# Post-norm transformer layer with rotary grouped-query attention and gated feed-forward

A Trainium2 kernel in raw Bass, and a series of changes to it. Each change is traced through the code, then its result is given.

Python first fills five instruction queues, one per engine, and each wait names a semaphore and a count already recorded when the wait is queued. Query and key projections are rotated, split into three bf16 parts and gathered into `Qt` and `Kt`; `maxima` finds row maxima through two `PSA` slots, and `turn_max` puts their negatives into three extra contraction rows, so that `scores` already has the maximum subtracted. ACT takes the exponential into eight `Pb` buffers, `weigh` accumulates numerators and denominators in `PV`, ACT copies them to `pvs`, SP moves numerators to `AT` and denominators to DRAM, and Pool multiplies `AT` by the reciprocals. `out_project`, a normalisation, the gated feed-forward over four blocks of 512 rows and a second normalisation follow. Semaphores alone order the engines and DMAs; the feed-forward buffers reuse the columns of `A` and `Bn`.

## The inputs

The reference program's inputs, by name, type and shape:

~~~text
L0_attn_x: float32 [2, 1024, 512]
L0_attn_Wq: float32 [512, 512]
L0_attn_bq: float32 [512]
L0_attn_Wk: float32 [128, 512]
L0_attn_bk: float32 [128]
L0_attn_Wv: float32 [128, 512]
L0_attn_bv: float32 [128]
L0_attn_Wo: float32 [512, 512]
L0_attn_bo: float32 [512]
L0_ffn_gate_w: float32 [1408, 512]
L0_ffn_up_w: float32 [1408, 512]
L0_ffn_down_w: float32 [512, 1408]
L0_ffn_gate_s: float32 [1408]
L0_ffn_up_s: float32 [1408]
L0_ffn_down_s: float32 [512]
~~~

## The kernel

This version passes the check below.

~~~python
from contextlib import ExitStack
import numpy as np
import concourse.bass as bass
import concourse.mybir as mybir
F32 = mybir.dt.float32
BF16 = mybir.dt.bfloat16
ALU = mybir.AluOpType
ACT = mybir.ActivationFunctionType
AX = mybir.AxisListType
B, T, D = 2, 1024, 512
NKV, HD, F = 8, 16, 1408
KT = D // 128
FI = F // 128
NG = B * NKV
LEAD = 3
NP_ = 8
QPART = (0, 0, 0, 1, 1, 2)
KPART = (0, 1, 2, 0, 1, 0)
class Count:
    def __init__(self, sem):
        self.sem, self.v = sem, 0
    def add(self, n=1):
        self.v += n
        return (self, self.v)
    def now(self):
        return (self, self.v)
class Queue:
    def __init__(self):
        self.items, self.seen = [], {}
    def wait(self, *points):
        for c, v in points:
            if v > self.seen.get(c, 0):
                self.seen[c] = v
                self.items.append(lambda e, c=c, v=v: e.wait_ge(c.sem, v))
    def do(self, fn, c=None, n=1):
        if c is None:
            self.items.append(fn)
            return None
        self.items.append(lambda e: fn(e).then_inc(c.sem, n))
        return c.add(n)
    def run(self, e):
        for f in self.items:
            f(e)
def post_ln_layer(nc, xT_d, x_d, wqk_d, wv_d, bqk_d, bv_d, wo_d, bo_d, wg_d, wu_d, wd_d, gs_d, us_d, ds_d,
                  cos_d, sin_d, id_d, out_d):
    mscr = nc.dram_tensor("mscr", [2, 96, 128], BF16, kind="Internal").ap()
    dscr = nc.dram_tensor("dscr", [8, 8, 1024], F32, kind="Internal").ap()
    rscr = nc.dram_tensor("rscr", [8, 8, 1024], F32, kind="Internal").ap()
    with ExitStack() as ctx:
        def sb(name, shape, dt=F32):
            return ctx.enter_context(nc.sbuf_tensor(name, shape, dt))
        def count(name):
            return Count(ctx.enter_context(nc.semaphore(name)))
        wo = sb("wo", [128, KT, 512])
        x1a = sb("x1a", [128, 8, 512])
        bo = sb("bo", [128, 512])
        ds = sb("ds", [128, 512])
        bv = sb("bv", [128, 128])
        bqk = sb("bqk", [128, 5])
        gs = sb("gs", [128, FI])
        us = sb("us", [128, FI])
        ident = sb("ident", [128, 128])
        identb = sb("identb", [128, 128], BF16)
        half = sb("half", [128, 8])
        st = sb("st", [128, 2, 6])
        mv = sb("mv", [128, 2, 2])
        ve = sb("ve", [128, 2, 2])
        nmx = sb("nmx", [128, 2, 32])
        rmx = sb("rmx", [128, 2, 32])
        mp = sb("mp", [128, 2, 96], BF16)
        mrow = sb("mrow", [96, 2, 128], BF16)
        dn = sb("dn", [128, 64])
        rn = sb("rn", [128, 64])
        A = sb("A", [128, 17152])
        wqk = A[:, 0:2560].rearrange("p (m k c) -> p m k c", m=5, k=KT)
        wv = A[:, 2560:3072].rearrange("p (k c) -> p k c", k=KT)
        xT = A[:, 3072:7168].rearrange("p (h k t) -> p h k t", h=2, k=KT)
        cosT = A[:, 7168:8192]
        sinT = A[:, 8192:9216]
        qraw = [A[:, 9216 + 1024 * i:10240 + 1024 * i] for i in range(2)]
        qrot = A[:, 11264:12288]
        QTp = [A[:, 12288 + 1536 * i:13824 + 1536 * i].bitcast(BF16).rearrange("p (a t) -> p a t", a=3)
               for i in range(2)]
        KTp = A[:, 15360:16896].bitcast(BF16).rearrange("p (a t) -> p a t", a=3)
        wg = A[:, 0:5632].rearrange("p (i k c) -> p i k c", i=FI, k=KT)
        wu = A[:, 5632:11264].rearrange("p (i k c) -> p i k c", i=FI, k=KT)
        wd = A[:, 11264:16896].rearrange("p (i c) -> p i c", i=FI)
        NB_ = 7680 + 512 * NP_ + 2208 + 1024 + 6144 + 1024
        Bn = sb("Bn", [128, NB_])
        o = 0
        Qt, Kt = [], []
        for i in range(3):
            Qt.append(Bn[:, o:o + 2048].bitcast(BF16).rearrange("p (g t) -> p g t", g=4))
            Kt.append(Bn[:, o + 2048:o + 2560].bitcast(BF16))
            o += 2560
        Pb = [Bn[:, o + 512 * i:o + 512 * i + 512] for i in range(NP_)]
        o += 512 * NP_
        Vflat = Bn[:, o:o + 2208]
        Vp = Bn[:, o:o + 2176].rearrange("p (b t v c) -> p b t v c", b=B, t=8, v=NKV)
        vo = o
        o += 2208
        pvs = [Bn[:, o + 512 * i:o + 512 * i + 512] for i in range(2)]
        o += 1024
        AT = [Bn[:, o + 1024 * i:o + 1024 * i + 1024] for i in range(6)]
        o += 6144
        RB = Bn[:, o:o + 1024]
        o += 1024
        assert o == NB_
        x1T = Bn[:, 0:8192].rearrange("p (b k t) -> p b k t", b=4, k=KT)
        fo = 8192
        sg = [Bn[:, fo + 512 * i:fo + 512 * i + 512] for i in range(2)]
        hT = [Bn[:, fo + 1024 + 512 * i:fo + 1536 + 512 * i] for i in range(3)]
        zz = [Bn[:, fo + 2560 + 512 * i:fo + 3072 + 512 * i] for i in range(4)]
        x1b = sb("x1b", [128, 8, 512])
        PSA = ctx.enter_context(nc.psum_tensor("PSA", [128, 4, 512], F32))
        PS2 = ctx.enter_context(nc.psum_tensor("PS2", [128, 2, 512], F32))
        PV = ctx.enter_context(nc.psum_tensor("PV", [128, 2, 512], F32))
        sp, pe, act, dve, pool = (Queue() for _ in range(5))
        def load(dst, src, name, q=sp):
            c = count(name)
            return q.do(lambda e: e.dma_start(dst, src), c, 16)
        r_wqk = [None] * 5
        r_xT = [[None, None], [None, None]]
        r_wqk[4] = load(wqk[:, 4], wqk_d[:, 4], "l_wk")
        r_xT[0][0] = load(xT[:, 0], xT_d[0, 0], "l_xT0")
        r_xT[0][1] = load(xT[:, 1], xT_d[0, 1], "l_xT1")
        r_bqk = load(bqk[:, :], bqk_d, "l_bqk")
        r_cos = load(cosT, cos_d, "l_cos")
        r_sin = load(sinT, sin_d, "l_sin")
        r_wqk[0] = load(wqk[:, 0], wqk_d[:, 0], "l_wq0")
        r_wv = load(wv, wv_d, "l_wv")
        r_bv = load(bv[:, :], bv_d, "l_bv")
        r_id = load(ident[:, :], id_d, "l_id2")
        for m in (1, 2, 3):
            r_wqk[m] = load(wqk[:, m], wqk_d[:, m], f"l_wq{m}")
        r_wo = load(wo[:, :, :], wo_d, "l_wo")
        r_bo = load(bo[:, :], bo_d, "l_bo")
        r_ds = load(ds[:, :], ds_d, "l_ds")
        r_gs = load(gs[:, :], gs_d, "l_gs")
        r_us = load(us[:, :], us_d, "l_us")
        c_x = [count(f"l_x{b}") for b in range(B)]
        r_x = [sp.do(lambda e: e.dma_start(x1a[:, :, :], x_d[0]), c_x[0], 16),
               sp.do(lambda e: e.dma_start(x1b[:, :, :], x_d[1]), c_x[1], 16)]
        x1 = [x1a[:, :, :], x1b[:, :, :]]
        c_cst = count("c_cst")
        dve.do(lambda e: e.memset(Vflat, 1.0), c_cst)
        for i in range(3):
            dve.do(lambda e, i=i: e.memset(Kt[i][96:99, :], 1.0), c_cst)
        r_cst = dve.do(lambda e: e.memset(half[:, :], -0.5), c_cst)
        c_idb = count("c_idb")
        act.wait(r_id)
        r_idb = act.do(lambda e: e.copy(identb[:, :], ident[:, :]), c_idb)
        c_xb = count("c_xb")
        r_xb = []
        def add_bo(b):
            pool.wait(r_x[b], r_bo)
            for t in range(8):
                v = pool.do(lambda e, t=t: e.tensor_tensor(x1[b][:, t, :], x1[b][:, t, :], bo[:, :], ALU.add), c_xb)
            r_xb.append(v)
        c_fill = count("c_fill")
        c_rel = [count("c_rel0"), count("c_rel1")]
        ring = [0]
        def slot():
            s = ring[0] % 2
            ring[0] += 1
            pe.wait(c_rel[s].now())
            return s, PSA[:, 2 * s:2 * s + 2, :]
        c_ev = count("c_ev")
        c_rot = count("c_rot")
        c_rp = count("c_rp")
        c_hm = count("c_hm")
        c_lp = count("c_lp")
        c_rep = [count(f"c_rep{i}") for i in range(3)]
        c_v = count("c_v")
        qn = [0]
        free_raw = [(), ()]
        free_rot = [()]
        free_parts = {0: [], 1: [], "k": []}
        r_parts = {}
        last_xT = {}
        def project(b, m, fast):
            s, ps = slot()
            pe.wait(r_wqk[m])
            for h in range(2):
                pe.wait(r_xT[b][h])
                for k in range(KT):
                    last = h == 1 and k == KT - 1
                    r = pe.do(lambda e, h=h, k=k: e.matmul(ps[:, h, :], wqk[:, m, k, :], xT[:, h, k, :],
                                                           start=(k == 0), stop=(k == KT - 1)),
                              c_fill if last else None)
            last_xT[b] = r
            i = qn[0] % 2
            qn[0] += 1
            raw = qraw[i]
            act.wait(r, r_bqk, *free_raw[i])
            r_ev = act.do(lambda e: e.activation(raw.rearrange("p (a t) -> p a t", a=2), ps, ACT.Identity,
                                                 bias=bqk[:, m:m + 1]), c_rel[s])
            sp.wait(r_ev, *free_rot[0])
            sp.do(lambda e: e.dma_start(qrot[0:64, :], raw[64:128, :]), c_rot, 16)
            r_rot = sp.do(lambda e: e.dma_start(qrot[64:128, :], raw[0:64, :]), c_rot, 16)
            q = dve if fast else pool
            q.wait(r_ev, r_rot, r_cos, r_sin)
            q.do(lambda e: e.tensor_tensor(raw, raw, cosT, ALU.mult), c_rp)
            r = q.do(lambda e: e.tensor_tensor(qrot, qrot, sinT, ALU.mult), c_rp)
            q.wait(r)
            r = q.do(lambda e: e.tensor_tensor(raw, raw, qrot, ALU.add), c_rp)
            key = "k" if m == 4 else m % 2
            dst = KTp if m == 4 else QTp[m % 2]
            yield
            act.wait(r, *free_parts[key])
            free_parts[key] = []
            r = act.do(lambda e: e.copy(dst[:, 0, :], raw), c_hm)
            yield
            dve.wait(r)
            r = dve.do(lambda e: e.tensor_tensor(qrot, raw, dst[:, 0, :], ALU.subtract), c_lp)
            free_raw[i] = (r,)
            yield
            act.wait(r)
            r = act.do(lambda e: e.copy(dst[:, 1, :], qrot), c_hm)
            yield
            dve.wait(r)
            r = dve.do(lambda e: e.tensor_tensor(dst[:, 2, :], qrot, dst[:, 1, :], ALU.subtract), c_lp)
            free_rot[0] = (r,)
            r_parts[b, m] = r
        def values(b):
            s, ps = slot()
            pe.wait(r_wv)
            for t in range(8):
                pe.wait(r_xT[b][t // 4])
                for k in range(KT):
                    last = t == 7 and k == KT - 1
                    r = pe.do(lambda e, t=t, k=k: e.matmul(
                        ps[:, t // 4, 128 * (t % 4):128 * (t % 4) + 128],
                        xT[:, t // 4, k, 128 * (t % 4):128 * (t % 4) + 128], wv[:, k, :],
                        start=(k == 0), stop=(k == KT - 1)), c_fill if last else None)
            last_xT[b] = r
            dve.wait(r, r_bv, r_cst)
            for h in range(2):
                dve.do(lambda e, h=h: e.tensor_tensor(
                    Vp[:, b, 4 * h:4 * h + 4, :, 0:HD],
                    ps[:, h, :].rearrange("p (t v c) -> p t v c", t=4, v=NKV),
                    bv[:, :].rearrange("p (o v c) -> p o v c", o=1, v=NKV).to_broadcast([128, 4, NKV, HD]),
                    ALU.add), c_v if h == 0 else c_rel[s])
            return c_rel[s].now()
        c_mr = [count(f"c_mr{i}") for i in range(3)]
        r_s2last = {}
        r_rep = {}
        def gather(n):
            b, kv = divmod(n, NKV)
            i = n % 3
            if n >= 3:
                sp.wait(r_s2last[n - 3])
            sp.wait(r_parts[b, 4])
            for j in range(6):
                v = sp.do(lambda e, j=j: e.dma_start(Kt[i][16 * j:16 * j + 16, :], KTp[kv:128:8, KPART[j], :]),
                          c_rep[i], 16)
            sp.wait(r_parts[b, kv // 2])
            src = QTp[(kv // 2) % 2]
            for g in range(4):
                for j in range(6):
                    v = sp.do(lambda e, j=j, g=g: e.dma_start(Qt[i][16 * j:16 * j + 16, g, :],
                                                              src[4 * (kv % 2) + g:128:8, QPART[j], :]),
                              c_rep[i], 16)
            r_rep[n] = v
            free_parts["k"].append(v)
            free_parts[(kv // 2) % 2].append(v)
        c_mx = count("c_mx")
        c_ms = count("c_ms")
        c_mrow = count("c_mrow")
        c_md = [count(f"c_md{i}") for i in range(2)]
        r_mx = {}
        r_mp = {}
        r_mr = {}
        r_mread = [(), ()]
        def maxima(n, g, qt):
            i = n % 3
            s, ps = slot()
            pe.wait(r_rep[n])
            for h in range(2):
                r = pe.do(lambda e, h=h: e.matmul(ps[:, h, :], Qt[i][0:96, g, 128 * qt:128 * qt + 128],
                                                  Kt[i][0:96, 512 * h:512 * h + 512], start=True, stop=True),
                          c_fill if h == 1 else None)
            dve.wait(r)
            if (g, qt) == (0, 0) and n >= 2:
                dve.wait(r_mp[n - 2])
            r_mx[n] = dve.do(lambda e: e.tensor_reduce(nmx[:, n % 2, 8 * g + qt:8 * g + qt + 1], ps, AX.XY,
                                                       ALU.max, negate=True), c_rel[s])
            r_mxs[n, s] = r_mx[n]
        r_mxs = {}
        def split_max(n):
            a, r_, m = nmx[:, n % 2, :], rmx[:, n % 2, :], mp[:, n % 2, :].rearrange("p (g a t) -> p g a t", g=4, a=3)
            av, rv = a.rearrange("p (g t) -> p g t", g=4), r_.rearrange("p (g t) -> p g t", g=4)
            dve.wait(r_mxs[n, 0], r_mxs[n, 1])
            if n >= 2:
                dve.wait(r_trd[n - 2])
            for k in range(2):
                src = av if k == 0 else rv
                r = dve.do(lambda e, k=k, src=src: e.tensor_copy(m[:, :, k, :], src), c_ms)
                dve.wait(r)
                dst = rv if k == 0 else m[:, :, 2, :]
                r = dve.do(lambda e, k=k, src=src, dst=dst: e.tensor_tensor(dst, src, m[:, :, k, :], ALU.subtract),
                           c_ms)
                dve.wait(r)
            r_mp[n] = r
        r_trd = {}
        def turn_max(n):
            s, ps = slot()
            pe.wait(r_mp[n], r_idb)
            pb = ps[0:96, 0, 0:64].bitcast(BF16)
            r = pe.do(lambda e: e.transpose(pb, mp[:, n % 2, :], identb[:, :]), c_fill)
            r_trd[n] = r
            dve.wait(r)
            if n >= 2:
                dve.wait(r_mw[n - 2])
            r = dve.do(lambda e: e.tensor_copy(mrow[:, n % 2, :], pb), c_rel[s])
            sp.wait(r)
            if n >= 2:
                sp.wait(r_mr[n - 2])
            r = sp.do(lambda e: e.dma_start(mscr[n % 2], mrow[:, n % 2, :]), c_md[n % 2], 16)
            r_mw[n] = r
            sp.wait(r)
            i = n % 3
            r_mr[n] = sp.do(lambda e: e.dma_start(
                Qt[i][96:99, :, :], mscr[n % 2].rearrange("(g a t) c -> a g (t c)", g=4, a=3)), c_mr[i], 16)
        r_mw = {}
        c_s2 = count("c_s2")
        c_exp = count("c_exp")
        c_pv = count("c_pv")
        c_pve = count("c_pve")
        s2n = [0]
        r_exp = {}
        r_pv = {}
        r_vp = {}
        r_pve = {}
        c_num = [count(f"c_num{i}") for i in range(2)]
        c_dr = count("c_dr")
        c_rc = count("c_rc")
        c_rw = count("c_rw")
        c_rb = count("c_rb")
        c_at = count("c_at")
        r_at = {}
        r_num = {}
        r_pj = {}
        r_den = {}
        def scores(n, qh, kt, g):
            i = n % 3
            c = s2n[0]
            s2n[0] += 1
            if c >= 2:
                pe.wait(r_exp[c - 2])
            pe.wait(r_mr[n], r_rep[n])
            r = pe.do(lambda e: e.matmul(PS2[:, c % 2, :], Kt[i][0:99, 128 * kt:128 * kt + 128],
                                         Qt[i][0:99, g, 512 * qh:512 * qh + 512], start=True, stop=True), c_s2)
            r_s2last[n] = r
            act.wait(r)
            if c >= NP_:
                act.wait(r_pv[(c - NP_) // 4])
            r_exp[c] = act.do(lambda e: e.activation(Pb[c % NP_], PS2[:, c % 2, :], ACT.Exp, scale=0.25), c_exp)
        def weigh(u):
            n, w = divmod(u, 16)
            qh, kt = divmod(w, 8)
            b, kv = divmod(n, NKV)
            bank = (2 * n + qh) % 2
            if kt == 0:
                pe.wait(r_vp[b])
                if 2 * n + qh >= 2:
                    pe.wait(r_pve[2 * n + qh - 2])
            for g in range(4):
                c = 4 * u + g
                pe.wait(r_exp[c])
                r = pe.do(lambda e, g=g, c=c: e.matmul(
                    PV[32 * g:32 * g + 32, bank, :],
                    Bn[:, vo + ((b * 8 + kt) * NKV + kv) * 17:vo + ((b * 8 + kt) * NKV + kv) * 17 + 32],
                    Pb[c % NP_], start=(kt == 0), stop=(kt == 7), tile_position=(0, 32 * g)),
                    c_pv if g == 3 else None)
            r_pv[u] = r
            if kt == 7:
                finish(n, qh, r)
        def finish(n, qh, r):
            b, kv = divmod(n, NKV)
            h = 2 * n + qh
            kc = b * 4 + kv // 2
            at = AT[kc % 6]
            act.wait(r)
            if h >= 2:
                act.wait(*r_num[h - 2])
            r_pve[h] = act.do(lambda e: e.copy(pvs[h % 2], PV[:, h % 2, :]), c_pve)
            sp.wait(r_pve[h])
            if kc >= 6:
                sp.wait(r_pj[0])
            for g in range(4):
                v = sp.do(lambda e, g=g: e.dma_start(
                    at[64 * (kv % 2) + 16 * g:64 * (kv % 2) + 16 * g + 16, 512 * qh:512 * qh + 512],
                    pvs[h % 2][32 * g:32 * g + 16, :]), c_num[h % 2], 16)
            d = sp.do(lambda e: e.dma_start(dscr[kc, 4 * (kv % 2):4 * (kv % 2) + 4, 512 * qh:512 * qh + 512],
                                            pvs[h % 2][16:128:32, :]), c_num[h % 2], 16)
            r_num[h] = (d,)
            if kv % 2 == 1 and qh == 1:
                sp.wait(*r_num[h - 1], *r_num[h])
                if kc >= 1:
                    sp.wait(r_recip[kc - 1])
                r = sp.do(lambda e: e.dma_start(dn[:, :], dscr[kc].rearrange("h (a c) -> (h a) c", c=64)), c_dr, 16)
                dve_later.append((kc, r))
        r_recip = {}
        r_rw = {}
        dve_later = []
        def reciprocals():
            while dve_later:
                kc, r = dve_later.pop(0)
                dve.wait(r)
                if kc >= 1:
                    dve.wait(r_rw[kc - 1])
                r_recip[kc] = dve.do(lambda e: e.reciprocal(rn[:, :], dn[:, :]), c_rc)
                sp.wait(r_recip[kc])
                r = sp.do(lambda e: e.dma_start(rscr[kc].rearrange("h (a c) -> (h a) c", c=64), rn[:, :]), c_rw, 16)
                r_rw[kc] = r
                sp.wait(r)
                if kc >= 1:
                    sp.wait(r_at[kc - 1])
                for h in range(8):
                    r = sp.do(lambda e, h=h: e.dma_start(
                        RB[16 * h:16 * h + 16, :], rscr[kc, h:h + 1, :].to_broadcast([16, 1024])), c_rb, 16)
                at = AT[kc % 6]
                pool.wait(r, r_num[4 * kc][0], r_num[4 * kc + 1][0], r_num[4 * kc + 2][0], r_num[4 * kc + 3][0])
                r_at[kc] = pool.do(lambda e: e.tensor_tensor(at, at, RB, ALU.mult), c_at)
        c_y = count("c_y")
        c_st = count("c_st")
        c_ve = count("c_ve")
        c_x1 = count("c_x1")
        r_x1 = {}
        def normalise(dst, src, r_src, done, then):
            dve.wait(*r_src, *last_ln)
            for j in range(2):
                r = dve.do(lambda e, j=j: e.bn_stats(st[:, j, :], src[j]), c_st)
            dve.wait(r)
            for j in range(2):
                r = dve.do(lambda e, j=j: e.bn_aggr(mv[:, j, :], st[:, j, :]), c_st)
            pool.wait(r, r_cst)
            r = pool.do(lambda e: e.tensor_scalar(ve[:, 0, :], mv[:, :, 1], 1e-5, None, ALU.add), c_ve)
            pool.wait(r)
            r = pool.do(lambda e: e.tensor_tensor(ve[:, 1, :], ve[:, 0, :], half[:, 0:2], ALU.pow), c_ve)
            yield
            dve.wait(r)
            for j in range(2):
                r = dve.do(lambda e, j=j: e.tensor_scalar(dst[j], src[j], mv[:, j, 0:1], ve[:, 1, j:j + 1],
                                                          ALU.subtract, ALU.mult), done)
            last_ln[:] = [r]
            then(r)
        last_ln = []
        def out_project(b, t2):
            s, ps = slot()
            pe.wait(r_wo)
            for j in range(2):
                t = 2 * t2 + j
                for k in range(KT):
                    kc = 4 * b + k
                    pe.wait(r_at[kc])
                    r = pe.do(lambda e, j=j, k=k, t=t, kc=kc: e.matmul(
                        ps[:, j, :], AT[kc % 6][:, 128 * t:128 * t + 128], wo[:, k, :],
                        start=(k == 0), stop=(k == KT - 1)), c_fill if (j, k) == (1, KT - 1) else None)
            r_pj[b] = r
            y = x1[b][:, 2 * t2:2 * t2 + 2, :]
            dve.wait(r, r_xb[b])
            r = dve.do(lambda e: e.tensor_tensor(y, y, ps, ALU.add), c_rel[s])
            rows = [x1[b][:, 2 * t2 + j, :] for j in range(2)]
            yield from normalise(rows, rows, [r], c_x1, lambda r: r_x1.__setitem__((b, t2), r))
        def whole(*gens):
            for g in gens:
                for _ in g:
                    pass
        def spread(gen, n, w, step):
            def go():
                try:
                    next(gen)
                except StopIteration:
                    return
                at = cur[0] + step
                background.setdefault(divmod(at, 16), []).append(go)
            background.setdefault((n, w), []).append(go)
        cur = [0]
        whole(project(0, 4, True), project(0, 0, True))
        r_vp[0] = values(0)
        gather(0)
        gather(1)
        background = {}
        def put(n, w, f):
            background.setdefault((n, w), []).append(f)
        stream = []
        for n in range(NG):
            stream += [(n, g, qt) for g in range(4) for qt in range(8)]
        pos = [0]
        def advance(k):
            for _ in range(k):
                if pos[0] < len(stream):
                    n, g, qt = stream[pos[0]]
                    if g == 0 and qt == 0:
                        pass
                    maxima(n, g, qt)
                    pos[0] += 1
                    if (g, qt) == (3, 7):
                        split_max(n)
                        turns.append(n)
                    elif (g, qt) == (0, 1) and turns:
                        turn_max(turns.pop(0))
        turns = []
        for k in range(32):
            advance(1)
            if k == 12:
                whole(project(0, 1, True))
        advance(2)
        while turns:
            turn_max(turns.pop(0))
        advance(2 * LEAD - 2)
        add_bo(0)
        add_bo(1)
        for m in (2, 3):
            spread(project(0, m, False), 2 * m - 3, 4, 2)
        def load_b1():
            sp.wait(last_xT[0])
            for h in range(2):
                r_xT[1][h] = load(xT[:, h], xT_d[1, h], f"l_xTb{h}")
        put(4, 0, load_b1)
        spread(project(1, 4, False), 5, 4, 2)
        spread(project(1, 0, False), 5, 14, 2)
        put(6, 14, lambda: r_vp.__setitem__(1, values(1)))
        for m in (1, 2, 3):
            spread(project(1, m, False), 2 * m + 5, 4, 2)
        r_w = {}
        def load_ffn():
            sp.wait(last_xT[1], r_parts[1, 3], r_rep[NG - 1])
            for i in range(FI):
                for nm, dst, src in (("g", wg, wg_d), ("u", wu, wu_d), ("d", wd, wd_d)):
                    r_w[nm, i] = load(dst[:, i], src[:, i], f"l_w{nm}{i}")
        for t2 in range(4):
            spread(out_project(0, t2), 9, 1 + 4 * t2, 2)
        for n in range(NG):
            if n + 2 < NG:
                put(n, 3 if n != 6 else 10, lambda n=n: gather(n + 2))
        put(14, 2, load_ffn)
        U = 16 * NG
        for u in range(U + 1):
            if u < U:
                n, w = divmod(u, 16)
                qh, kt = divmod(w, 8)
                for g in (0, 1):
                    scores(n, qh, kt, g)
                advance(1)
                for g in (2, 3):
                    scores(n, qh, kt, g)
                advance(1)
            if u >= 1:
                weigh(u - 1)
            if u < U:
                cur[0] = u
                if w == 3 or u == U - 1:
                    reciprocals()
                for f in background.get((n, w), []):
                    f()
                while pos[0] >= len(stream) and turns:
                    turn_max(turns.pop(0))
        reciprocals()
        tail = [out_project(1, t2) for t2 in range(4)]
        for g in tail:
            next(g)
            whole(g)
        c_xt = count("c_xt")
        r_xt = {}
        free_b = [r_exp[4 * U - 1], r_pv[U - 1]]
        def turn_x1(tb, pair):
            b = tb // 2
            t2 = 2 * (tb % 2) + pair
            s, ps = slot()
            pe.wait(r_x1[b, t2], r_id)
            for j in range(2):
                for k in range(KT):
                    r = pe.do(lambda e, j=j, k=k: e.transpose(ps[:, j, 128 * k:128 * k + 128],
                                                              x1[b][:, 2 * t2 + j, 128 * k:128 * k + 128],
                                                              ident[:, :]), c_fill if (j, k) == (1, KT - 1) else None)
            act.wait(r, *free_b)
            for j in range(2):
                c0 = 256 * pair + 128 * j
                r = act.do(lambda e, j=j, c0=c0: e.copy(x1T[:, tb, :, c0:c0 + 128],
                                                        ps[:, j, :].rearrange("p (k c) -> p k c", k=KT)),
                           c_xt if j == 0 else c_rel[s])
            r_xt[tb] = r_xt.get(tb, []) + [r]
        c_sg = count("c_sg")
        c_dn = count("c_dn")
        c_z = count("c_z")
        c_o = count("c_o")
        c_out = [count(f"c_out{i}") for i in range(4)]
        r_h = {}
        r_sgf = {}
        r_dn = {}
        r_zf = {}
        r_zd = [(), ()]
        def gate_up(tb, i):
            s, ps = slot()
            pe.wait(r_w["g", i], r_w["u", i], *r_xt[tb])
            for j, w in ((0, wg), (1, wu)):
                for k in range(KT):
                    r = pe.do(lambda e, j=j, w=w, k=k: e.matmul(ps[:, j, :], w[:, i, k, :], x1T[:, tb, k, :],
                                                                start=(k == 0), stop=(k == KT - 1)),
                              c_fill if (j, k) == (1, KT - 1) else None)
            q = tb * FI + i
            act.wait(r, r_gs, *free_b)
            if q >= 2:
                act.wait(r_h[q - 2])
            r = act.do(lambda e: e.activation(sg[q % 2], ps[:, 0, :], ACT.Silu, scale=gs[:, i:i + 1]), c_sg)
            dve.wait(r, r_us)
            if q >= 3:
                dve.wait(r_dn[q - 3])
            r_h[q] = dve.do(lambda e: e.scalar_tensor_tensor(out=hT[q % 3], in0=ps[:, 1, :], scalar=us[:, i:i + 1],
                                                             in1=sg[q % 2], op0=ALU.mult, op1=ALU.mult), c_rel[s])
        def bank(t):
            return PS2[:, t, :] if t < 2 else PV[:, t - 2, :]
        def down(tb, i):
            q = tb * FI + i
            pe.wait(r_h[q], r_w["d", i])
            if i == 0:
                pe.wait(*(free_b + [r_pve[2 * NG - 1], r_pve[2 * NG - 2]] if tb == 0 else r_zf[tb - 1]))
            for t in range(4):
                r = pe.do(lambda e, t=t: e.matmul(bank(t), hT[q % 3][:, 128 * t:128 * t + 128], wd[:, i, :],
                                                  start=(i == 0), stop=(i == FI - 1)), c_dn if t == 3 else None)
            r_dn[q] = r
        def second_norm(tb):
            b = tb // 2
            r_zf[tb] = []
            dve.wait(r_dn[tb * FI + FI - 1], r_ds)
            for t in range(4):
                dve.wait(*r_zd[t // 2])
                r = dve.do(lambda e, t=t: e.tensor_tensor(zz[t], bank(t), ds[:, :], ALU.mult), c_z)
                r_zf[tb].append(r)
            for p in range(2):
                for j in range(2):
                    t = 2 * p + j
                    xt = x1[b][:, 4 * (tb % 2) + t, :]
                    dve.wait(r_zf[tb][t])
                    r = dve.do(lambda e, t=t, xt=xt: e.tensor_tensor(zz[t], zz[t], xt, ALU.add), c_z)
                rows = [zz[2 * p], zz[2 * p + 1]]
                got = []
                whole(normalise(rows, rows, [r], c_o, got.append))
                sp.wait(got[0])
                t0 = 512 * tb + 256 * p
                for j in range(2):
                    v = sp.do(lambda e, j=j, t0=t0, p=p: e.dma_start(
                        out_d[t0 + 128 * j:t0 + 128 * j + 128, :], zz[2 * p + j]), c_out[p], 16)
                r_zd[p] = (v,)
        for pair in range(2):
            turn_x1(0, pair)
        seq = [(tb, i) for tb in range(4) for i in range(FI)]
        for k, (tb, i) in enumerate(seq):
            gate_up(tb, i)
            if i in (4, 6) and tb < 3:
                turn_x1(tb + 1, 0 if i == 4 else 1)
            if k >= 1:
                down(*seq[k - 1])
                if seq[k - 1][1] == FI - 1:
                    second_norm(seq[k - 1][0])
        down(*seq[-1])
        second_norm(3)
        sp.wait(c_out[0].now(), c_out[1].now(), c_num[0].now(), c_num[1].now(), c_rw.now(), c_md[0].now(), c_md[1].now())
        block = ctx.enter_context(nc.Block())
        @block.sync
        def _(e):
            sp.run(e)
        @block.tensor
        def _(e):
            pe.run(e)
        @block.scalar
        def _(e):
            act.run(e)
        @block.vector
        def _(e):
            dve.run(e)
        @block.gpsimd
        def _(e):
            pool.run(e)
def kernel(**inputs):
    import concourse.bacc as bacc
    from concourse.bass_utils import run_bass_kernel_spmd
    g = {k: np.asarray(v) for k, v in inputs.items()}
    x = g["L0_attn_x"]
    perm = np.array([16 * h + 8 * a + d for a in range(2) for d in range(8) for h in range(8)])
    wqk = np.concatenate([g["L0_attn_Wq"].reshape(4, 128, D)[:, perm], g["L0_attn_Wk"][perm][None]])
    bqk = np.concatenate([g["L0_attn_bq"].reshape(4, 128)[:, perm], g["L0_attn_bk"][perm][None]])
    rows = lambda v, n=128: np.ascontiguousarray(np.broadcast_to(v[None, :], (n, v.shape[0])))
    inv = (np.float32(1) / np.power(np.float32(10000), np.arange(0, 16, 2, dtype=np.float32) / np.float32(16)))
    ang = (inv.astype(np.float32)[:, None] * np.arange(T, dtype=np.float32)[None]).astype(np.float64)
    cos, sin = np.cos(ang).astype(np.float32), np.sin(ang).astype(np.float32)
    cosT = np.concatenate([np.repeat(cos, 8, 0)] * 2)
    sinT = np.concatenate([np.repeat(-sin, 8, 0), np.repeat(sin, 8, 0)])
    arrays = {
        "xT": x.transpose(0, 2, 1).reshape(B, KT, 128, 2, 512).transpose(0, 3, 2, 1, 4),
        "x": x.reshape(B, 8, 128, D).transpose(0, 2, 1, 3),
        "wqk": wqk.reshape(5, 128, KT, 128).transpose(3, 0, 2, 1),
        "wv": g["L0_attn_Wv"].reshape(128, KT, 128).transpose(2, 1, 0),
        "bqk": bqk.T,
        "bv": rows(g["L0_attn_bv"]),
        "wo": g["L0_attn_Wo"].T.reshape(KT, 128, D).transpose(1, 0, 2),
        "bo": rows(g["L0_attn_bo"]),
        "wg": g["L0_ffn_gate_w"].reshape(FI, 128, KT, 128).transpose(3, 0, 2, 1),
        "wu": g["L0_ffn_up_w"].reshape(FI, 128, KT, 128).transpose(3, 0, 2, 1),
        "wd": g["L0_ffn_down_w"].reshape(D, FI, 128).transpose(2, 1, 0),
        "gs": g["L0_ffn_gate_s"].reshape(FI, 128).T,
        "us": g["L0_ffn_up_s"].reshape(FI, 128).T,
        "ds": rows(g["L0_ffn_down_s"]),
        "cosT": cosT,
        "sinT": sinT,
        "ident": np.eye(128, dtype=np.float32),
    }
    arrays = {f"in_{k}": np.ascontiguousarray(v) for k, v in arrays.items()}
    nc = bacc.Bacc("TRN2", target_bir_lowering=False, num_devices=1)
    args = [nc.dram_tensor(k, v.shape, mybir.dt.from_np(v.dtype), kind="ExternalInput").ap()
            for k, v in arrays.items()]
    out = nc.dram_tensor("out_dram", (B * T, D), F32, kind="ExternalOutput").ap()
    post_ln_layer(nc, *args, out)
    r = run_bass_kernel_spmd(nc, [arrays], core_ids=[0])
    return r.results[0]["out_dram"].reshape(B, T, D)
~~~

## The check

Each version is built for the chip and then run in the instruction-level simulator with its race detector on. The run must end, and the outputs must be finite and agree with the reference within bounds. A version can fail by a data race (a PSUM bank conflict among them), a semaphore race, a deadlock, NaN or inf, wrong values, a read of memory that it has not written, or a refusal by the build. The simulator fills memory that was never written with NaN and refuses most reads of bytes that still belong to an earlier tile.

## Change 1, to the kernel above

~~~diff
--- before.py
+++ after.py
@@ -333,6 +333,7 @@
         r_vp = {}
         r_pve = {}
         c_num = [count(f"c_num{i}") for i in range(2)]
+        c_den = count("c_den")
         c_dr = count("c_dr")
         c_rc = count("c_rc")
         c_rw = count("c_rw")
@@ -393,10 +394,10 @@
                     at[64 * (kv % 2) + 16 * g:64 * (kv % 2) + 16 * g + 16, 512 * qh:512 * qh + 512],
                     pvs[h % 2][32 * g:32 * g + 16, :]), c_num[h % 2], 16)
             d = sp.do(lambda e: e.dma_start(dscr[kc, 4 * (kv % 2):4 * (kv % 2) + 4, 512 * qh:512 * qh + 512],
-                                            pvs[h % 2][16:128:32, :]), c_num[h % 2], 16)
-            r_num[h] = (d,)
+                                            pvs[h % 2][16:128:32, :]), c_den, 16)
+            r_num[h] = (v, d)
             if kv % 2 == 1 and qh == 1:
-                sp.wait(*r_num[h - 1], *r_num[h])
+                sp.wait(d)
                 if kc >= 1:
                     sp.wait(r_recip[kc - 1])
                 r = sp.do(lambda e: e.dma_start(dn[:, :], dscr[kc].rearrange("h (a c) -> (h a) c", c=64)), c_dr, 16)
~~~

The change puts the stores of the softmax denominators into `dscr` on a new semaphore `c_den`, makes `r_num[h]` a pair, and waits for `d` alone before `dn` is loaded. Two things are to be checked: whether each wait on `c_den` is met only when the stores it stands for have landed, and whether `r_num[...][0]` still covers every numerator written to `AT` before Pool multiplies it.

In `finish`, SP issues `d` for h = 0 after `r_pve[0]` and `d` for h = 1 after `r_pve[1]`. ACT's copies for these two skip the `r_num` wait, which stands under `if h >= 2:`, and SP's first wait on `c_den` is `sp.wait(d)` at h = 3. One store takes `c_den` to 16, the other to 32. At h = 2 `act.wait(*r_num[h - 2])` asks for 16. The Trainium skill, "DMA: Bandwidth & Descriptors", states that a DMA's engines finish independently and that two DMAs in flight on one semaphore can fill the count together. With no wait on `c_den` between the two stores, their increments are likely unordered for the race detector, and those of h = 1 can then meet the wait as well.

`r_num[h][0]` is now `v`, the fourth numerator DMA, with 64 counts per h on `c_num[h % 2]`. ACT waits for `v` of h - 2 before refilling that buffer, so these counts never mix and Pool's four waits cover every numerator. The wait on `c_den` is what breaks.

Verdict: it fails with a semaphore race.

Result: the version failed with a semaphore race.

~~~text
SemaphoreRace: Activation (I-6978) waits for semaphore $149 c_den >= 16, which can be met by SP (I-183) (incremented it to 16) and also by SP (I-193) (incremented it to 32): on hardware the wait may pass after either.
~~~

## Change 2, to the kernel above

~~~diff
--- before.py
+++ after.py
@@ -44,7 +44,8 @@
 def post_ln_layer(nc, xT_d, x_d, wqk_d, wv_d, bqk_d, bv_d, wo_d, bo_d, wg_d, wu_d, wd_d, gs_d, us_d, ds_d,
                   cos_d, sin_d, id_d, out_d):
     mscr = nc.dram_tensor("mscr", [2, 96, 128], BF16, kind="Internal").ap()
-    dscr = nc.dram_tensor("dscr", [8, 8, 1024], F32, kind="Internal").ap()
+    pscr = nc.dram_tensor("pscr", [3, 3, 128, 1024], BF16, kind="Internal").ap()
+    vscr = nc.dram_tensor("vscr", [8, 256, 1024], F32, kind="Internal").ap()
     rscr = nc.dram_tensor("rscr", [8, 8, 1024], F32, kind="Internal").ap()
     with ExitStack() as ctx:
         def sb(name, shape, dt=F32):
@@ -176,6 +177,8 @@
         free_raw = [(), ()]
         free_rot = [()]
         free_parts = {0: [], 1: [], "k": []}
+        free_scr = [[], [], []]
+        c_parts = [count(f"c_parts{i}") for i in range(3)]
         r_parts = {}
         last_xT = {}
         def project(b, m, fast):
@@ -280,6 +283,8 @@
                 r = pe.do(lambda e, h=h: e.matmul(ps[:, h, :], Qt[i][0:96, g, 128 * qt:128 * qt + 128],
                                                   Kt[i][0:96, 512 * h:512 * h + 512], start=True, stop=True),
                           c_fill if h == 1 else None)
+                if h == 0:
+                    yield
             dve.wait(r)
             if (g, qt) == (0, 0) and n >= 2:
                 dve.wait(r_mp[n - 2])
@@ -386,21 +391,21 @@
                 act.wait(*r_num[h - 2])
             r_pve[h] = act.do(lambda e: e.copy(pvs[h % 2], PV[:, h % 2, :]), c_pve)
             sp.wait(r_pve[h])
-            if kc >= 6:
-                sp.wait(r_pj[0])
-            for g in range(4):
-                v = sp.do(lambda e, g=g: e.dma_start(
-                    at[64 * (kv % 2) + 16 * g:64 * (kv % 2) + 16 * g + 16, 512 * qh:512 * qh + 512],
-                    pvs[h % 2][32 * g:32 * g + 16, :]), c_num[h % 2], 16)
-            d = sp.do(lambda e: e.dma_start(dscr[kc, 4 * (kv % 2):4 * (kv % 2) + 4, 512 * qh:512 * qh + 512],
-                                            pvs[h % 2][16:128:32, :]), c_num[h % 2], 16)
-            r_num[h] = (d,)
+            rows = slice(128 * (kv % 2), 128 * (kv % 2) + 128)
+            v = sp.do(lambda e: e.dma_start(vscr[kc, rows, 512 * qh:512 * qh + 512], pvs[h % 2]), c_num[h % 2], 16)
+            r_num[h] = (v,)
             if kv % 2 == 1 and qh == 1:
                 sp.wait(*r_num[h - 1], *r_num[h])
                 if kc >= 1:
                     sp.wait(r_recip[kc - 1])
-                r = sp.do(lambda e: e.dma_start(dn[:, :], dscr[kc].rearrange("h (a c) -> (h a) c", c=64)), c_dr, 16)
+                src = vscr[kc].rearrange("(h r) t -> h r t", r=32)
+                r = sp.do(lambda e: e.dma_start(dn[:, :], src[:, 16, :].rearrange("h (a c) -> h a c", c=64)), c_dr, 16)
                 dve_later.append((kc, r))
+                if kc >= 6:
+                    sp.wait(r_pj[0])
+                r_nr[kc] = sp.do(lambda e: e.dma_start(at, src[:, 0:16, :]), c_nr[kc % 2], 16)
+        c_nr = [count(f"c_nr{i}") for i in range(2)]
+        r_nr = {}
         r_recip = {}
         r_rw = {}
         dve_later = []
@@ -417,11 +422,10 @@
                 sp.wait(r)
                 if kc >= 1:
                     sp.wait(r_at[kc - 1])
-                for h in range(8):
-                    r = sp.do(lambda e, h=h: e.dma_start(
-                        RB[16 * h:16 * h + 16, :], rscr[kc, h:h + 1, :].to_broadcast([16, 1024])), c_rb, 16)
+                r = sp.do(lambda e: e.dma_start(
+                    RB, rscr[kc].rearrange("(h o) t -> h o t", o=1).to_broadcast([8, 16, 1024])), c_rb, 16)
                 at = AT[kc % 6]
-                pool.wait(r, r_num[4 * kc][0], r_num[4 * kc + 1][0], r_num[4 * kc + 2][0], r_num[4 * kc + 3][0])
+                pool.wait(r, r_nr[kc])
                 r_at[kc] = pool.do(lambda e: e.tensor_tensor(at, at, RB, ALU.mult), c_at)
         c_y = count("c_y")
         c_st = count("c_st")
@@ -488,29 +492,26 @@
         stream = []
         for n in range(NG):
             stream += [(n, g, qt) for g in range(4) for qt in range(8)]
-        pos = [0]
+        def steps():
+            for n, g, qt in stream:
+                yield from maxima(n, g, qt)
+                if (g, qt) == (3, 7):
+                    split_max(n)
+                    turns.append(n)
+                elif (g, qt) == (0, 1) and turns:
+                    turn_max(turns.pop(0))
+                yield
+        halves = steps()
         def advance(k):
             for _ in range(k):
-                if pos[0] < len(stream):
-                    n, g, qt = stream[pos[0]]
-                    if g == 0 and qt == 0:
-                        pass
-                    maxima(n, g, qt)
-                    pos[0] += 1
-                    if (g, qt) == (3, 7):
-                        split_max(n)
-                        turns.append(n)
-                    elif (g, qt) == (0, 1) and turns:
-                        turn_max(turns.pop(0))
+                next(halves, None)
         turns = []
         for k in range(32):
-            advance(1)
+            advance(2)
             if k == 12:
                 whole(project(0, 1, True))
-        advance(2)
-        while turns:
-            turn_max(turns.pop(0))
-        advance(2 * LEAD - 2)
+        advance(4)
+        advance(4 * LEAD - 4)
         add_bo(0)
         add_bo(1)
         for m in (2, 3):
@@ -542,12 +543,9 @@
             if u < U:
                 n, w = divmod(u, 16)
                 qh, kt = divmod(w, 8)
-                for g in (0, 1):
+                for g in range(4):
                     scores(n, qh, kt, g)
-                advance(1)
-                for g in (2, 3):
-                    scores(n, qh, kt, g)
-                advance(1)
+                    advance(1)
             if u >= 1:
                 weigh(u - 1)
             if u < U:
@@ -556,13 +554,9 @@
                     reciprocals()
                 for f in background.get((n, w), []):
                     f()
-                while pos[0] >= len(stream) and turns:
+                if n == NG - 2 and w == 15 - LEAD:
                     turn_max(turns.pop(0))
         reciprocals()
-        tail = [out_project(1, t2) for t2 in range(4)]
-        for g in tail:
-            next(g)
-            whole(g)
         c_xt = count("c_xt")
         r_xt = {}
         free_b = [r_exp[4 * U - 1], r_pv[U - 1]]
@@ -650,6 +644,8 @@
         seq = [(tb, i) for tb in range(4) for i in range(FI)]
         for k, (tb, i) in enumerate(seq):
             gate_up(tb, i)
+            if tb == 0 and i in (3, 5, 7, 9):
+                whole(out_project(1, (i - 3) // 2))
             if i in (4, 6) and tb < 3:
                 turn_x1(tb + 1, 0 if i == 4 else 1)
             if k >= 1:
~~~

The change stages attention outputs through `vscr` with fewer, larger DMAs, splits `maxima` into half steps, and moves the second batch's `out_project` into the feed-forward loop. Two things are to be checked: whether a `PSA` slot taken by `maxima` stays its own across the `yield` until `c_rel` counts it, and whether `out_project(1, ...)` finds its `AT` data intact and finishes before `turn_x1` needs its rows.

`slot()` alternates two `PSA` slots, and PE waits only for releases already counted, so a held slot stays safe until the second further `slot()` call. A tile takes two `next(halves, None)` calls: one up to the `yield` after h = 0, one through the `tensor_reduce` counted on `c_rel[s]`. Before the loop the calls come as `advance(2)`, `advance(4)` and `4 * LEAD - 4` = 8; inside it four per u, with only `scores`, which writes `PS2`, between them. `project`, `weigh` and the background work follow an even number of calls, so no `slot()` falls within a tile.

For batch 1 `kc` is 4 to 7, in `AT[4]`, `AT[5]`, `AT[0]` and `AT[1]`. Loads 6 and 7 wait on `r_pj[0]`, and each matmul waits on `r_at[kc]`. `AT` spans columns 15008 to 21152 of `Bn`; `zz`, the highest feed-forward buffer, ends at 12800. The four calls come at tb = 0, i = 3, 5, 7, 9. The first `turn_x1` on batch 1 comes at tb = 1, i = 4 and waits on `r_x1[1, 0]`, already set.

Verdict: it passes the check.

Result: the version passed the check.

## Change 3, on top of change 2

~~~diff
--- before.py
+++ after.py
@@ -224,7 +224,11 @@
             dve.wait(r)
             r = dve.do(lambda e: e.tensor_tensor(dst[:, 2, :], qrot, dst[:, 1, :], ALU.subtract), c_lp)
             free_rot[0] = (r,)
-            r_parts[b, m] = r
+            d = 2 if m == 4 else m % 2
+            sp.wait(r, *free_scr[d])
+            free_scr[d] = []
+            r_parts[b, m] = sp.do(lambda e: e.dma_start(pscr[d].rearrange("a p t -> p a t"), dst), c_parts[d], 16)
+            free_parts[key] = [r_parts[b, m]]
         def values(b):
             s, ps = slot()
             pe.wait(r_wv)
@@ -254,19 +258,18 @@
             if n >= 3:
                 sp.wait(r_s2last[n - 3])
             sp.wait(r_parts[b, 4])
+            h0 = 4 * (kv % 2)
+            ks = pscr[2].rearrange("a (r h) t -> a r h t", h=8)[:, :, kv, :]
+            qs = pscr[(kv // 2) % 2].rearrange("a (r h) t -> a r h t", h=8)[:, :, h0:h0 + 4, :]
+            for r0, n_ in ((0, 3), (3, 2), (5, 1)):
+                for j in range(r0, r0 + n_):
+                    sp.do(lambda e, j=j: e.dma_start(Kt[i][16 * j:16 * j + 16, :], ks[KPART[j]]), c_rep[i], 16)
+            sp.wait(r_parts[b, kv // 2])
             for j in range(6):
-                v = sp.do(lambda e, j=j: e.dma_start(Kt[i][16 * j:16 * j + 16, :], KTp[kv:128:8, KPART[j], :]),
-                          c_rep[i], 16)
-            sp.wait(r_parts[b, kv // 2])
-            src = QTp[(kv // 2) % 2]
-            for g in range(4):
-                for j in range(6):
-                    v = sp.do(lambda e, j=j, g=g: e.dma_start(Qt[i][16 * j:16 * j + 16, g, :],
-                                                              src[4 * (kv % 2) + g:128:8, QPART[j], :]),
-                              c_rep[i], 16)
+                v = sp.do(lambda e, j=j: e.dma_start(Qt[i][16 * j:16 * j + 16, :, :], qs[QPART[j]]), c_rep[i], 16)
             r_rep[n] = v
-            free_parts["k"].append(v)
-            free_parts[(kv // 2) % 2].append(v)
+            free_scr[2].append(v)
+            free_scr[(kv // 2) % 2].append(v)
         c_mx = count("c_mx")
         c_ms = count("c_ms")
         c_mrow = count("c_mrow")
~~~

The change stores each projection's three bf16 parts to `pscr` in DRAM and has `gather` read `Kt` and `Qt` from there in fewer DMAs. Two things are to be checked: whether `free_scr` makes each rewrite of `pscr[d]` wait for every gather of its old contents, and whether the rearranged views `ks` and `qs` deliver the same rows in the same order as the strided reads of `KTp` and `QTp`.

Each `gather(n)` issues 12 DMAs, 192 counts on `c_rep[n % 3]`, and appends its last point to `free_scr[2]` and to the entry of its Q buffer. `project` stores in its fifth step, behind `sp.wait(r, *free_scr[d])`. Batch 1's K is stored at n = 5, w = 12, and gathers 0 to 7 are queued by n = 5, w = 3. Q stores for m = 2 and 3 of batch 0, then 0 to 3 of batch 1, come at n = 1, 3, 6, 7, 9, 11, each after the two gathers of its old contents: 0-1, 2-3, 4-5, 6-7, 8-9, 10-11. Gather n + 3 waits on `r_s2last[n]`, whose matmul waited on `r_rep[n]`, so the counts on one `c_rep` stay apart.

The store places row p of part a at `pscr[d][a, p]`. With p = 8r + h, `ks` takes p = 8r + kv, the 16 rows of `KTp[kv:128:8]`. `qs` takes p = 8r + h0 + g, the rows that start at `4 * (kv % 2) + g`, and its axes r, g, t match `Qt[i][16 * j:16 * j + 16, :, :]`.

Verdict: it passes the check.

Result: the version passed the check.

## Change 4, on top of change 3

~~~diff
--- before.py
+++ after.py
@@ -406,8 +406,8 @@
                 dve_later.append((kc, r))
                 if kc >= 6:
                     sp.wait(r_pj[0])
-                r_nr[kc] = sp.do(lambda e: e.dma_start(at, src[:, 0:16, :]), c_nr[kc % 2], 16)
-        c_nr = [count(f"c_nr{i}") for i in range(2)]
+                r_nr[kc] = sp.do(lambda e: e.dma_start(at, src[:, 0:16, :]), c_nr, 16)
+        c_nr = count("c_nr")
         r_nr = {}
         r_recip = {}
         r_rw = {}
~~~

The change replaces the two alternating `c_nr` semaphores, which count the loads of numerators from `vscr` into `AT`, with a single one. Two things are to be checked: whether the load for `kc` is known to have landed before the load for `kc + 1` can raise `c_nr`, and whether Pool's wait on `r_nr[kc]` guarantees that all of `AT[kc % 6]` is present before the multiply by `RB`.

Load `kc` is issued at n = 2kc + 2, w = 0, and for kc = 0 to 6 `reciprocals()` queues Pool's wait on `r_nr[kc]` at w = 3. For kc = 0 to 4 a `project` starts at n = 2kc + 3, w = 4 with its rotation on Pool, behind that wait; SP's `sp.wait(r, *free_scr[d])` at w = 12 follows the rotation, so load kc + 1 comes after load kc has landed. The last `project` starts at n = 11. Load 5 takes `c_nr` to 96 at n = 12, and load 6 to 112 at n = 14, w = 0. Ahead of load 6 SP waits on `r_num`, `r_recip[5]` and `r_pj[0]`, whose matmuls stand behind `r_at[0]` to `r_at[3]`; `sp.wait(r_at[kc - 1])` for `r_at[5]` is queued later, at w = 3.

Pool's wait for load 5 asks for 96. None of these waits covers Pool's wait for load 5 or load 5's own increment, so for the race detector the increment of load 6 can likely meet the wait for 96 as well.

Verdict: it fails with a semaphore race.

Result: the version failed with a semaphore race.

~~~text
SemaphoreRace: SP (I-538) increments semaphore 157:c_nr from 96 to 112 and is not ordered after Pool (I-10667)'s wait for it >= 96, which can be met by SP (I-483) (incremented it to 96) and also by this update: on hardware the wait may pass after either.
~~~

## Change 5, to the kernel above

This one passes the check and is taken as given; a later change starts from it.

~~~diff
--- before.py
+++ after.py
@@ -333,6 +333,7 @@
         r_vp = {}
         r_pve = {}
         c_num = [count(f"c_num{i}") for i in range(2)]
+        c_den = count("c_den")
         c_dr = count("c_dr")
         c_rc = count("c_rc")
         c_rw = count("c_rw")
@@ -658,7 +659,7 @@
                     second_norm(seq[k - 1][0])
         down(*seq[-1])
         second_norm(3)
-        sp.wait(c_out[0].now(), c_out[1].now(), c_num[0].now(), c_num[1].now(), c_rw.now(), c_md[0].now(), c_md[1].now())
+        sp.wait(c_out[0].now(), c_out[1].now(), c_den.now(), c_rw.now(), c_md[0].now(), c_md[1].now())
         block = ctx.enter_context(nc.Block())
         @block.sync
         def _(e):
~~~

## Change 6, on top of change 3

~~~diff
--- before.py
+++ after.py
@@ -79,7 +79,7 @@
         cosT = A[:, 7168:8192]
         sinT = A[:, 8192:9216]
         qraw = [A[:, 9216 + 1024 * i:10240 + 1024 * i] for i in range(2)]
-        qrot = A[:, 11264:12288]
+        qrots = [A[:, 11264:12288], sb("qrot1", [128, 1024])[:, :]]
         QTp = [A[:, 12288 + 1536 * i:13824 + 1536 * i].bitcast(BF16).rearrange("p (a t) -> p a t", a=3)
                for i in range(2)]
         KTp = A[:, 15360:16896].bitcast(BF16).rearrange("p (a t) -> p a t", a=3)
@@ -114,8 +114,8 @@
         zz = [Bn[:, fo + 2560 + 512 * i:fo + 3072 + 512 * i] for i in range(4)]
         x1b = sb("x1b", [128, 8, 512])
         PSA = ctx.enter_context(nc.psum_tensor("PSA", [128, 4, 512], F32))
-        PS2 = ctx.enter_context(nc.psum_tensor("PS2", [128, 2, 512], F32))
-        PV = ctx.enter_context(nc.psum_tensor("PV", [128, 2, 512], F32))
+        PS2 = ctx.enter_context(nc.psum_tensor("PS2", [128, 3, 512], F32))
+        PV = ctx.enter_context(nc.psum_tensor("PV", [128, 512], F32))
         sp, pe, act, dve, pool = (Queue() for _ in range(5))
         def load(dst, src, name, q=sp):
             c = count(name)
@@ -167,7 +167,7 @@
             pe.wait(c_rel[s].now())
             return s, PSA[:, 2 * s:2 * s + 2, :]
         c_ev = count("c_ev")
-        c_rot = count("c_rot")
+        c_rot = [count(f"c_rot{i}") for i in range(2)]
         c_rp = count("c_rp")
         c_hm = count("c_hm")
         c_lp = count("c_lp")
@@ -175,7 +175,7 @@
         c_v = count("c_v")
         qn = [0]
         free_raw = [(), ()]
-        free_rot = [()]
+        free_rot = [(), ()]
         free_parts = {0: [], 1: [], "k": []}
         free_scr = [[], [], []]
         c_parts = [count(f"c_parts{i}") for i in range(3)]
@@ -194,13 +194,13 @@
             last_xT[b] = r
             i = qn[0] % 2
             qn[0] += 1
-            raw = qraw[i]
+            raw, qrot = qraw[i], qrots[i]
             act.wait(r, r_bqk, *free_raw[i])
             r_ev = act.do(lambda e: e.activation(raw.rearrange("p (a t) -> p a t", a=2), ps, ACT.Identity,
                                                  bias=bqk[:, m:m + 1]), c_rel[s])
-            sp.wait(r_ev, *free_rot[0])
-            sp.do(lambda e: e.dma_start(qrot[0:64, :], raw[64:128, :]), c_rot, 16)
-            r_rot = sp.do(lambda e: e.dma_start(qrot[64:128, :], raw[0:64, :]), c_rot, 16)
+            sp.wait(r_ev, *free_rot[i])
+            sp.do(lambda e: e.dma_start(qrot[0:64, :], raw[64:128, :]), c_rot[i], 16)
+            r_rot = sp.do(lambda e: e.dma_start(qrot[64:128, :], raw[0:64, :]), c_rot[i], 16)
             q = dve if fast else pool
             q.wait(r_ev, r_rot, r_cos, r_sin)
             q.do(lambda e: e.tensor_tensor(raw, raw, cosT, ALU.mult), c_rp)
@@ -368,16 +368,15 @@
             n, w = divmod(u, 16)
             qh, kt = divmod(w, 8)
             b, kv = divmod(n, NKV)
-            bank = (2 * n + qh) % 2
             if kt == 0:
                 pe.wait(r_vp[b])
-                if 2 * n + qh >= 2:
-                    pe.wait(r_pve[2 * n + qh - 2])
+                if u >= 8:
+                    pe.wait(r_pve[2 * n + qh - 1])
             for g in range(4):
                 c = 4 * u + g
                 pe.wait(r_exp[c])
                 r = pe.do(lambda e, g=g, c=c: e.matmul(
-                    PV[32 * g:32 * g + 32, bank, :],
+                    PV[32 * g:32 * g + 32, :],
                     Bn[:, vo + ((b * 8 + kt) * NKV + kv) * 17:vo + ((b * 8 + kt) * NKV + kv) * 17 + 32],
                     Pb[c % NP_], start=(kt == 0), stop=(kt == 7), tile_position=(0, 32 * g)),
                     c_pv if g == 3 else None)
@@ -392,7 +391,7 @@
             act.wait(r)
             if h >= 2:
                 act.wait(*r_num[h - 2])
-            r_pve[h] = act.do(lambda e: e.copy(pvs[h % 2], PV[:, h % 2, :]), c_pve)
+            r_pve[h] = act.do(lambda e: e.copy(pvs[h % 2], PV[:, :]), c_pve)
             sp.wait(r_pve[h])
             rows = slice(128 * (kv % 2), 128 * (kv % 2) + 128)
             v = sp.do(lambda e: e.dma_start(vscr[kc, rows, 512 * qh:512 * qh + 512], pvs[h % 2]), c_num[h % 2], 16)
@@ -475,13 +474,14 @@
             for g in gens:
                 for _ in g:
                     pass
-        def spread(gen, n, w, step):
+        def spread(gen, n, w, steps_):
+            steps_ = iter(steps_)
             def go():
                 try:
                     next(gen)
                 except StopIteration:
                     return
-                at = cur[0] + step
+                at = cur[0] + next(steps_, 2)
                 background.setdefault(divmod(at, 16), []).append(go)
             background.setdefault((n, w), []).append(go)
         cur = [0]
@@ -518,17 +518,17 @@
         add_bo(0)
         add_bo(1)
         for m in (2, 3):
-            spread(project(0, m, False), 2 * m - 3, 4, 2)
+            spread(project(0, m, False), 2 * m - 3, 4, (5,))
         def load_b1():
             sp.wait(last_xT[0])
             for h in range(2):
                 r_xT[1][h] = load(xT[:, h], xT_d[1, h], f"l_xTb{h}")
         put(4, 0, load_b1)
-        spread(project(1, 4, False), 5, 4, 2)
-        spread(project(1, 0, False), 5, 14, 2)
+        spread(project(1, 4, False), 5, 4, (5,))
+        spread(project(1, 0, False), 5, 14, (5,))
         put(6, 14, lambda: r_vp.__setitem__(1, values(1)))
         for m in (1, 2, 3):
-            spread(project(1, m, False), 2 * m + 5, 4, 2)
+            spread(project(1, m, False), 2 * m + 5, 4, (5,))
         r_w = {}
         def load_ffn():
             sp.wait(last_xT[1], r_parts[1, 3], r_rep[NG - 1])
@@ -536,7 +536,7 @@
                 for nm, dst, src in (("g", wg, wg_d), ("u", wu, wu_d), ("d", wd, wd_d)):
                     r_w[nm, i] = load(dst[:, i], src[:, i], f"l_w{nm}{i}")
         for t2 in range(4):
-            spread(out_project(0, t2), 9, 1 + 4 * t2, 2)
+            spread(out_project(0, t2), 9, 1 + 4 * t2, (2,))
         for n in range(NG):
             if n + 2 < NG:
                 put(n, 3 if n != 6 else 10, lambda n=n: gather(n + 2))
@@ -609,7 +609,7 @@
             r_h[q] = dve.do(lambda e: e.scalar_tensor_tensor(out=hT[q % 3], in0=ps[:, 1, :], scalar=us[:, i:i + 1],
                                                              in1=sg[q % 2], op0=ALU.mult, op1=ALU.mult), c_rel[s])
         def bank(t):
-            return PS2[:, t, :] if t < 2 else PV[:, t - 2, :]
+            return PS2[:, t, :] if t < 3 else PV[:, :]
         def down(tb, i):
             q = tb * FI + i
             pe.wait(r_h[q], r_w["d", i])
~~~

The change adds a second `qrot` buffer with its own semaphore, gives `PS2` three banks and `PV` one, and respaces the background projections. Two things are to be checked: whether each accumulation in `PV` starts only after `finish` has copied the previous one out, and whether every projection reaches its last step, setting `r_parts`, before the `gather` that looks it up.

`weigh` opens head half h = 2n + qh at kt = 0, where u = 8h. From u = 8 on it queues `pe.wait(r_pve[2 * n + qh - 1])`, the point of ACT's copy of `PV` that `finish` queued when the preceding `weigh` reached kt = 7. The `start=True` matmuls thus follow the copy-out of half h - 1. `down` waits for `r_pve[2 * NG - 1]` before it takes `PV`, and 4 + 3 + 1 banks make 8.

A spread `project` steps at w, w + 5, w + 7, w + 9, w + 11, and the fifth step sets `r_parts`. Starts at w = 4 of n = 1, 3, 5, 7, 9, 11 end at w = 15; gathers 4, 6, 10, 12, 14 follow at w = 3 of the next n. `project(1, 0)` ends at n = 6, w = 9, and `gather(8)` comes at w = 10. It overlaps `project(1, 4)`, with i = 0 against 1. `free_rot[0] = (r,)` leaves entry 1 empty, but SP itself passes `sp.wait(r, *free_scr[d])` after the last read of `qrot`, before the next `project` with i = 1.

Verdict: it passes the check.

Result: the version passed the check.

## Change 7, on top of change 5

~~~diff
--- before.py
+++ after.py
@@ -394,10 +394,10 @@
                     at[64 * (kv % 2) + 16 * g:64 * (kv % 2) + 16 * g + 16, 512 * qh:512 * qh + 512],
                     pvs[h % 2][32 * g:32 * g + 16, :]), c_num[h % 2], 16)
             d = sp.do(lambda e: e.dma_start(dscr[kc, 4 * (kv % 2):4 * (kv % 2) + 4, 512 * qh:512 * qh + 512],
-                                            pvs[h % 2][16:128:32, :]), c_num[h % 2], 16)
-            r_num[h] = (d,)
+                                            pvs[h % 2][16:128:32, :]), c_den, 16)
+            r_num[h] = (v, d)
             if kv % 2 == 1 and qh == 1:
-                sp.wait(*r_num[h - 1], *r_num[h])
+                sp.wait(d)
                 if kc >= 1:
                     sp.wait(r_recip[kc - 1])
                 r = sp.do(lambda e: e.dma_start(dn[:, :], dscr[kc].rearrange("h (a c) -> (h a) c", c=64)), c_dr, 16)
~~~

The change counts the denominator stores to `dscr` on `c_den`, keeps both `v` and `d` in `r_num[h]`, and waits for `d` alone before loading `dn`. Two things are to be checked: whether a wait for an intermediate value of `c_den` can be met only by the stores it names, and whether the last numerator DMAs on `c_num` are waited for although the closing `sp.wait` omits them.

For h = 2 `act.wait(*r_num[h - 2])` asks for `c_num[0]` >= 64 and `c_den` >= 16 before ACT refills `pvs[0]`. `c_den` serves both `pvs` buffers: SP issues the store of h = 0 after `r_pve[0]`, that of h = 1 after `r_pve[1]`, and waits on `c_den` first at h = 3, for 64. Each store has 4 rows on both sides. The Trainium skill, "DMA: Bandwidth & Descriptors", states that such a DMA from SP uses 4 engines and that the sequencer writes the remaining 12 counts at once. With 12 of each store's 16 counts written at issue and no wait on `c_den` between the two stores, their increments are likely unordered for the race detector, so ACT's wait for 16 can be met by that of h = 1 as well.

The numerators of h = 30 and 31 bring each `c_num` to 16 × 64 = 1024. Pool waits on `r_num[4 * kc][0]` to `r_num[4 * kc + 3][0]` for kc = 7 before its multiply, and PE's last `out_project` calls wait on `r_at[7]`, so these DMAs are covered. The intermediate wait on `c_den` can be met by a store that it does not name.

Verdict: it fails with a semaphore race.

Result: the version failed with a semaphore race.

~~~text
SemaphoreRace: Activation (I-6976) waits for semaphore $149 c_den >= 16, which can be met by SP (I-183) (incremented it to 16) and also by SP (I-193) (incremented it to 32): on hardware the wait may pass after either.
~~~
